# A change to a kernel

A Trainium2 kernel in raw Bass. Each change is traced through the code before it is run; then its result is given, and at the end why.

## The inputs

From the reference program:

~~~python
kernel_name = 'mk_gnn_preln_d4_gnn_r8_81ebe8'
~~~

The reference program's inputs, by name, type and shape:

~~~text
x: float32 [12500, 64]
src: int32 [212500]
dst: int32 [212500]
edge_attr_64: float32 [212500, 64]
edge_weight: float32 [212500]
L0_gnn_weight: float32 [16, 64]
L0_gnn_gamma: float32 [64]
L0_gnn_beta: float32 [64]
L1_gnn_weight: float32 [64, 64]
L1_gnn_bias: float32 [64]
L2_gnn_W1: float32 [64, 64]
L2_gnn_b1: float32 [64]
L2_gnn_W2: float32 [64, 64]
L2_gnn_b2: float32 [64]
L3_gnn_u: float32 [16, 64]
L3_gnn_W1a: float32 [128, 64]
L3_gnn_g1a: float32 [64]
L3_gnn_b1a: float32 [64]
L3_gnn_W1b: float32 [64, 64]
L3_gnn_g1b: float32 [64]
L3_gnn_b1b: float32 [64]
L3_gnn_W2a: float32 [192, 64]
L3_gnn_g2a: float32 [64]
L3_gnn_b2a: float32 [64]
L3_gnn_W2b: float32 [64, 64]
L3_gnn_g2b: float32 [64]
L3_gnn_b2b: float32 [64]
~~~

## The kernel

This version passes the check below. Parts that the changes do not touch are left out, as marked.

~~~python
from contextlib import ExitStack
import concourse.bass as bass
from concourse import mybir
F32 = mybir.dt.float32
BF16 = mybir.dt.bfloat16
I32 = mybir.dt.int32
I16 = mybir.dt.int16
ALU = mybir.AluOpType
ACT = mybir.ActivationFunctionType
AX = mybir.AxisListType.X
ENG = mybir.EngineType
P = 128
N = 12500
E = 212500
D = 64
NB = -(-N // P)
NP = NB * P
LAST = N - (NB - 1) * P
NT = -(-E // P)
VALID = E - (NT - 1) * P
CH = 16
RING = 128
CHUNKS = RING // CH
UNIT = RING
TP = -(-NT // UNIT) * UNIT
# ... lines 26 to 30 left out
KC = -(-KS // P)
TS = 1760
GRAN = 4
# ... lines 34 to 38 left out
GROUPS_D = 576
assert GROUPS_D * P * GRAN >= E + (GRAN - 1) * NB * NB + GRAN * NB * (P - 1)
TD = GROUPS_D * GRAN
TSX = -(-TS // P) * P
BLANK_ROW = TS * P
AIMED = 660
KD = -(-AIMED // P)
PARTS = 3 * D
ROW2 = PARTS // 2 + 2
ROW3 = D
# ... lines 49 to 55 stand in the diff
ROWA = D + 1
BODY = 160
BODIES = TS // BODY
CB = 8
DEEP = 5
# ... lines 61 to 67 left out
BANK_COUNT = 8
BANK = 512
SPARE = NB + 2
BUCKETS = NB + 1
RW = D + 1
# ... lines 73 to 75 left out
SB = 16
Q = NB // 2
GP = 7
GROUPS = Q // GP
EPS = 1e-5
ACT_BUCKETS = 60
SHRUNK = 1 - 2.0 ** -17
BOTH = 2 * SPARE * RW
# ... lines 84 to 89 stand in the diff
class Memory:
    pass
SERIAL = []
def new_semaphore(nc, name):
    SERIAL.append(name)
    return nc.alloc_semaphore(name=f"{name}_{len(SERIAL)}")
def sems(nc, *names):
    return {n: new_semaphore(nc, n) for n in names}
def ring(nc, name, n):
    return [new_semaphore(nc, f"{name}{i}_") for i in range(n)]
def node_rows(ap, lo, hi):
    return ap[lo * P:hi * P, :].rearrange("(b p) f -> p b f", p=P)
def allocate(nc, ctx):
    def sb(name, shape, dt=F32):
        return ctx.enter_context(nc.sbuf_tensor(name, shape, dt))
# ... lines 105 to 108 left out
    arena = sb("arena", [P, ARENA])
    m.both = arena[:, 0:BOTH]
# ... lines 111 to 113 left out
    m.work = arena[:, BOTH + EXT + NODE:BOTH + EXT + 2 * NODE]
    half = SPARE * D
# ... lines 116 to 122 left out
    at = BANK_COUNT * 3 * RW
# ... lines 124 to 129 left out
    at = SPARE * PARTS // 2
# ... lines 131 to 142 left out
    at = NB * (PARTS + 1)
# ... lines 144 to 146 left out
    m.ring_attr = arena[:, at:at + 3 * 3 * CB * ROWA]
    at += 3 * 3 * CB * ROWA
    m.onehot2 = arena[:, at:at + SB * P].bitcast(BF16).rearrange("p (c h f s) -> p c h f s", c=2, f=P, s=CB)
    at += SB * P
    attr_onehot = arena[:, at:at + CB * P // 2]
# ... lines 152 to 161 stand in the diff
    m.fourth_ring = arena[:, at + 5 * CB * REC_ATTR:at + 5 * CB * REC_ATTR + 40 * RW]
    assert at + 5 * CB * REC_ATTR + 40 * RW <= top
    m.onehot8 = m.work[:, 0:4 * CB * P].rearrange("p (c s f) -> p c s f", c=4, s=CB)
    m.together = (m.ext[:, 0:GP * P], m.ext[:, GP * P:2 * GP * P])
# ... lines 166 to 172 stand in the diff
    m.dst_sorted = tables[:, at:at + TSX]
    at += TSX
    m.lanes_sorted = tables[:, at:at + TSX // 2].bitcast(BF16)
    at += TSX // 2
    m.numbers16 = tables[:, at:at + CB * P // 2].bitcast(BF16).rearrange("p (f s) -> p f s", s=CB)
    at += CB * P // 2
    m.lanes_target = tables[:, at:at + TD // 2].bitcast(BF16)
    at += TD // 2
    m.granule = tables[:, at:at + AIMED].bitcast(I32)
# ... lines 182 to 184 left out
    free = at + 2 * AIMED
    assert free + AIMED <= 4 * TP
    m.group_ends = m.granule_no
    m.group_steps = tables[:, at - TD // 2:at - TD // 2 + AIMED * 3 // 2].bitcast(BF16).rearrange("p (k n) -> p k n", n=3)
    assert AIMED * 3 <= TD
# ... lines 190 to 197 stand in the diff
    m.target_block, m.target_bank, m.target_row = m.plan[0:1, 0:KD * P], m.plan[64:65, 0:KD * P], m.plan[0:1, KD * P:2 * KD * P]
    assert 2 * KD * P <= KC * P
    m.tiles_upto = sb("tiles_upto", [P, NB], I32)
    m.last_tile = sb("last_tile", [P, NB], I32)
    m.target_upto = sb("target_upto", [P, NB], I32)
    m.attr_upto = sb("attr_upto", [P, NB], I32)
    m.blank_record = sb("blank_record", [P, REC])
    m.sorted_i = sb("sorted_i", [P, 2, KT], I32)
    m.idx = sb("idx", [P, RING], I32)
# ... lines 207 to 214 stand in the diff
    m.row = {n: sb(f"row_{n}", [P, D]) for n in ROWS}
    m.valid, m.twice, m.u0 = sb("valid", [P, 1]), sb("twice", [P, 1]), sb("u0", [D, 1])
    m.share = sb("share", [P, 1])
    m.zero = sb("zero", [P, P])
    m.ident = sb("ident", [P, P])
    m.upto = sb("upto", [P, P])
# ... lines 221 to 228 stand in the diff
    m.block_base = sb("block_base", [P, SPARE])
    m.block_part = sb("block_part", [P, SPARE])
    m.dout = sb("degree_out", [P, NB])
    m.din = sb("degree_in", [P, NB])
# ... lines 233 to 239 left out
    m.banks = ctx.enter_context(nc.psum_tensor("banks", [P, 8 * 512], F32))
    m.psum = [m.banks[:, i * 512:(i + 1) * 512] for i in range(8)]
# ... lines 242 to 247 left out
    m.expanded3 = dram("expanded3", (TS * P + GRAN, ROW3))
    m.sorted = dram("sorted_edges", (TSS * P, REC))
    m.table = dram("node_table", (NP, D))
    return m
def constants(nc, m):
    with ExitStack() as ctx:
        s = sems(nc, "iotas", "blank")
        block = ctx.enter_context(nc.Block())
# ... lines 256 to 292 left out
def plan_edges(nc, m, a):
    with ExitStack() as ctx:
        s = sems(nc, "src_in", "dst_in", "ew_in", "flat_in", "ends_in", "x_in", "numbers", "rows16", "rows_out",
                 "keys", "tiles", "plan_out", "plan_in", "narrow", "bias", "less", "less_act", "halved", "hist",
                 "summed", "tiles_of", "upto_known", "blank", "lane", "ended", "rows", "filled", "loaded", "u_done")
        sb = lambda name, shape, dt=F32: ctx.enter_context(nc.sbuf_tensor(name, shape, dt))
# ... lines 299 to 302 left out
        rows_i = sb("rows_i", [P, 3, KC], I32)
# ... lines 304 to 310 left out
        at = lambda n: m.both[:, n * TP:(n + 1) * TP]
        src_i, dst_i, wide, lane_i, junk = (at(n) for n in range(5))
# ... lines 313 to 316 left out
        sums = flat[:, TP:2 * TP].bitcast(I32)
# ... lines 318 to 322 left out
        block = ctx.enter_context(nc.Block())
# ... lines 324 to 337 left out
            sp.wait_ge(s["tiles"], 5)
# ... lines 339 to 419 left out
            rows("tiles")
# ... lines 421 to 455 left out
            v.tensor_copy(blk, ended[:, :]).then_inc(s["rows"], 1)
            dve.wait_ge(s["rows"], 1)
            v.tensor_scalar(bank, blk, BANK_COUNT - 1, None, ALU.bitwise_and).then_inc(s["rows"], 1)
# ... lines 459 to 465 left out
        def _(pe):
            pe.wait_ge(s["loaded"], 16 * LOADS)
            nc.tensor.matmul(m.psum[3][:, 0:1], m.wu[:, :], m.u0[:, :], start=True, stop=True).then_inc(s["u_done"], 1)
            pe.wait_ge(s["hist"], 1)
            nc.tensor.matmul(m.psum[1][0:NB, 0:1], hist[:, 0:NB], m.ones[:, 0:1], start=True, stop=True).then_inc(s["summed"], 1)
            pe.wait_ge(s["tiles_of"], 4)
            nc.tensor.matmul(m.psum[2][:, 0:BUCKETS], wide_tiles[0:NB, :], m.upto[0:NB, 0:BUCKETS], start=True, stop=True
                             ).then_inc(s["summed"], 1)
# ... lines 474 to 478 left out
        to = h if table is None else centred
# ... lines 480 to 482 left out
        block = ctx.enter_context(nc.Block())
# ... lines 484 to 529 left out
            def _(sp):
                for n, part in enumerate(halves):
                    sp.wait_ge(s["normed"], n + 1)
                    sp.dma_start(table[:, part, :], to[:, part, :]).then_inc(s["kept"], 16)
                sp.wait_ge(s["kept"], 32)
BANKS = ((0, 4), (4, GP))
def group_of(array, group, lo=0, hi=GP, width=D):
    stride = array.shape[2]
    flat = array.rearrange("p b f -> p (b f)")
    part = flat[:, bass.ds(group * (GP * 2 * stride) + lo * 2 * stride, (hi - lo) * 2 * stride)]
    return part.rearrange("p (b f) -> p b f", f=stride)[:, :, 0:width]
def after(u, n=0):
# ... lines 542 to 544 left out
def in_pairs(engine, units, body, lead=None):
# ... lines 546 to 558 left out
    rows = to.rearrange("p (b f) -> p b f", f=D)
# ... lines 560 to 562 left out
def node_product(nc, m, sources, weight, put, rows=None, low_beyond=False):
    with ExitStack() as ctx:
        s = sems(nc, "brought", "turned", "columns", "product", "put", "partial", "low", "kept")
        block = ctx.enter_context(nc.Block())
        @block.gpsimd
        def _(pool):
            def body(i, n):
                g = 2 * i + n
                pool.wait_ge(s["turned"], two_before(g))
                settle(pool)
                bring(nc, pool, sources, g, m.together[n]).then_inc(s["brought"], 1)
            pool.sem_inc(s["turned"], 4)
            in_pairs(pool, GROUPS, body)
# ... lines 576 to 599 left out
        def _(act):
            def body(i, n):
                g = 2 * i + n
                act.wait_ge(s["product"], two_before(g))
                for b, (lo, hi) in enumerate(BANKS):
                    act.wait_ge(s["turned"], after(g, b + 1))
                    nc.scalar.activation(m.turned[n][:, lo * P:hi * P], m.psum[n * 2 + b][:, 0:(hi - lo) * P],
                                         ACT.Copy).then_inc(s["columns"], 1)
            act.sem_inc(s["product"], 4)
            in_pairs(act, GROUPS, body)
        @block.vector
        def _(dve):
            def body(i, n):
                g = 2 * i + n
                for b, (lo, hi) in enumerate(BANKS):
                    dve.wait_ge(s["product"], after(g, b + 1))
                    put(dve, s["partial"], g, b, m.psum[4 + n * 2 + b][:, 0:(hi - lo) * P]
                        .rearrange("p (b f) -> p b f", f=D)).then_inc(s["put"], 1)
# ... lines 618 to 645 left out
    lo, hi = BANKS[b]
# ... lines 647 to 651 left out
        lo, hi = BANKS[b]
        has_edge = m.din[:, bass.ds(g * (2 * GP) + 2 * lo, 2 * (hi - lo))].unsqueeze(2).to_broadcast([P, 2 * (hi - lo), D])
        part = group_of(to, g, lo, hi)
# ... lines 655 to 658 left out
def settle(engine):
    engine.nop(nofuse=True)
def run_values(nc, engine, ap, most):
    _, values = nc.values_load_multi_w_load_instructions(
        ap, engines=(engine,), min_val=0, max_val=most, skip_runtime_bounds_check_because="the plan bounds them")
    return values
# ... lines 665 to 668 left out
def scatter_by_source(nc, m, a):
    with ExitStack() as ctx:
        s = sems(nc, "blank", "onehot", "z", "z_added", "cleared", "opened", "seeded", "marked", "ranked", "placed", "moved", "idx",
                 "scaled", "row", "hid", "counted", "below", "held")
        rec_attr = ring(nc, "rec_attr", 2)
        rows_in = ring(nc, "rows_in", CHUNKS)
        attr_in = ring(nc, "attr_in", 2)
# ... lines 676 to 678 left out
        block = ctx.enter_context(nc.Block())
        out = m.out_ring.rearrange("p (s f) -> p s f", f=REC)
        zero16 = m.zero[:, :].bitcast(BF16)
        attr_tiles = a["attr_t"].rearrange("p (t f) -> p t f", f=D)
        half = RING // 2
        rank, upto_block = m.psum[4][:, 0:BUCKETS], m.psum[7][:, 0:BUCKETS]
        QUAD = 4
# ... lines 686 to 735 left out
            v.tensor_copy(rank, m.counters[:, :]).then_inc(s["blank"], 1)
# ... lines 737 to 739 left out
            v.sem_inc(s["idx"], 2)
            v.sem_inc(s["onehot"], EARLY)
# ... lines 742 to 767 left out
                    v.scalar_tensor_tensor(m.idx[:, to:to + CH], lane, float(TSS), tile, ALU.mult, ALU.add).then_inc(s["idx"], 1)
# ... lines 769 to 855 left out
            act.sem_inc(s["row"], PAIRS_EARLY)
# ... lines 857 to 913 left out
        s = sems(nc, "blank", "lanes", "targets", "rest", "lo", "onehot", "room", "summed", "copied", "evacuated", "halfway", "whole")
        rec_in = ring(nc, "rec_in", DEEP)
        block = ctx.enter_context(nc.Block())
        chunks = BODY // SB
        assert chunks % DEEP == 0
        width = 3 * RW
        early = DEEP * SB
# ... lines 921 to 924 left out
        tiles = lambda c: slice(c % DEEP * SB, c % DEEP * SB + SB)
        value = lambda c, n: rings[:, n, tiles(c), 0:RW]
        part = lambda c, n: upper[:, n, tiles(c), 0:RW, 1]
# ... lines 928 to 939 left out
                        sp.sem_inc(s["room"], CB)
# ... lines 941 to 946 left out
            v.tensor_copy(m.numbers16[:, :, :], m.iota_row[:, :].unsqueeze(2).to_broadcast([P, P, CB])).then_inc(s["blank"], 1)
            v.sem_inc(s["rest"], 1)
            dve.wait_ge(s["blank"], 2)
            v.sem_inc(s["evacuated"], BANK_COUNT)
# ... lines 951 to 956 left out
                    v.tensor_copy(lanes.unsqueeze(2), rings[:, 0, tiles(c), REC_LANE:REC_LANE + 1]).then_inc(s["lanes"], 1)
                    v.tensor_copy(m.dst_sorted[:, bass.ds(n * SB, SB)].unsqueeze(2), rings[:, 0, tiles(c), REC_DST:REC_DST + 1]
                                  ).then_inc(s["targets"], 1)
                    v.tensor_tensor(value(c, 1), value(c, 0), part(c, 0), ALU.subtract).then_inc(s["rest"], 1)
# ... lines 961 to 966 left out
                    v.tensor_tensor(value(c, 2), value(c, 1), part(c, 1), ALU.subtract).then_inc(s["lo"], 1)
        @block.tensor
        def _(pe):
            pe.sem_inc(s["summed"], early)
# ... lines 971 to 989 left out
            act.sem_inc(s["whole"], BANK_COUNT)
# ... lines 991 to 1006 left out
                g.tensor_tensor(sums[:, b, :], hi, mid, ALU.add).then_inc(s["halfway"], 1)
                pool.wait_ge(s["halfway"], b + 1)
                g.tensor_tensor(sums[:, b, :], sums[:, b, :], lo, ALU.add).then_inc(s["whole"], 1)
            pool.wait_ge(s["whole"], BANK_COUNT + NB)
            g.tensor_copy(m.dout[:, :].unsqueeze(2), sums[:, :, D:RW])
def plan_targets(nc, m):
    with ExitStack() as ctx:
        s = sems(nc, "made", "turned", "numbers", "stored", "back", "clear", "known", "picked", "chosen")
        sb = lambda name, shape, dt=F32: ctx.enter_context(nc.sbuf_tensor(name, shape, dt))
        at = lambda n: m.both[0:NB, n * SPARE:n * SPARE + BUCKETS]
        whole = lambda n: m.both[:, n * SPARE:n * SPARE + BUCKETS]
        upto, held, held_i, q, sources, targets, ends, shift = (at(n) for n in range(8))
        table = m.both[0:BUCKETS, 8 * SPARE:10 * SPARE]
        wide, before, junk = m.both[0:NB, 10 * SPARE:10 * SPARE + P], whole(12), whole(13)
        group_no, block_of, row_of = (m.both[:, 14 * SPARE + n * KD:14 * SPARE + (n + 1) * KD] for n in range(3))
        rows_i = m.both[:, 15 * SPARE:15 * SPARE + 3 * KD].bitcast(I32).rearrange("p (r c) -> p r c", r=3)
        first, steps = whole(17), whole(18)
        wide_at = lambda n: m.both[:, 20 * SPARE + n * AIMED:20 * SPARE + (n + 1) * AIMED]
        known, picks, rest, base = wide_at(0)[0:BUCKETS, :], wide_at(1)[0:BUCKETS, :], wide_at(2)[0:BUCKETS, :], wide_at(3)
        steps_of = lambda n: m.group_steps[0:BUCKETS, :, n]
        half = AIMED // 2
        need, need_f, start = (m.both[0:NB, 16 * SPARE + n:16 * SPARE + n + 1] for n in range(3))
        counts = m.psum[7][0:NB, 0:BUCKETS]
        block = ctx.enter_context(nc.Block())
        @block.vector
        def _(dve):
            v = nc.vector
            made = 0
            def link(ins):
                nonlocal made
                ins.then_inc(s["made"], 1)
                made += 1
                dve.wait_ge(s["made"], made)
# ... lines 1040 to 1075 left out
            dve.wait_ge(s["numbers"], 1)
# ... lines 1077 to 1082 left out
            link(v.tensor_copy(steps[:, 0:1], first[:, 0:1]))
            link(v.tensor_tensor(steps[:, 1:NB], first[:, 1:NB], first[:, 0:NB - 1], ALU.subtract))
            for c in range(KD):
                link(v.scalar_tensor_tensor(junk[:, 0:NB], before[:, 0:NB], group_no[:, c:c + 1], steps[:, 0:NB], ALU.is_le, ALU.mult,
                                            accum_out=row_of[:, c:c + 1]))
# ... lines 1088 to 1095 stand in the diff
            dve.wait_ge(s["known"], 16)
            link(v.tensor_copy(rest, known.bitcast(I32)))
            v.tensor_scalar(picks, rest, m.lane_no[0:BUCKETS, :], None, ALU.is_equal).then_inc(s["picked"], 1)
            dve.wait_ge(s["chosen"], 4)
            dve.wait_ge(s["numbers"], 2)
# ... lines 1101 to 1108 left out
        def _(pe):
# ... lines 1110 to 1118 left out
            for n in range(4):
                nc.tensor.matmul(m.psum[n][0:BUCKETS, 0:half], table[:, n // 2 * SPARE:n // 2 * SPARE + BUCKETS],
                                 picks[:, n % 2 * half:(n % 2 + 1) * half], start=True, stop=True).then_inc(s["chosen"], 1)
        @block.gpsimd
        def _(pool):
            nc.gpsimd.iota(group_no, pattern=[[P, KD]], base=0, channel_multiplier=1,
                           allow_small_or_imprecise_dtypes=True).then_inc(s["numbers"], 1)
            nc.gpsimd.iota(base, pattern=[[P, AIMED]], base=0, channel_multiplier=0,
                           allow_small_or_imprecise_dtypes=True).then_inc(s["numbers"], 1)
# ... lines 1128 to 1138 left out
def split_parts(nc, m, with_lanes):
    with ExitStack() as ctx:
        s = sems(nc, "high", "rest", "middle", "low", "lanes", "lanes_out", "stored", "blank")
        work = m.work[:, 0:NB * D].rearrange("p (b f) -> p b f", f=D)
        rest = m.h[:, :, 0:D]
        part = lambda n, rows: m.parts[:, rows, n * D:(n + 1) * D]
        halves = (slice(0, NB // 2), slice(NB // 2, NB))
        lane_rows = m.lane_rows.rearrange("p c t -> p (c t)")[:, 0:TSX]
        QUAD = BANK
        block = ctx.enter_context(nc.Block())
# ... lines 1149 to 1154 left out
                v.tensor_tensor(rest[:, rows, :], work[:, rows, :], part(0, rows), ALU.subtract).then_inc(s["rest"], 1)
# ... lines 1156 to 1173 left out
            def _(pe):
                for n in range(0, TSX, P):
                    done = nc.tensor.matmul(m.psum[n // QUAD][:, n % QUAD:n % QUAD + P], m.lanes_sorted[:, n:n + P], m.ident16[:, :],
                                            start=True, stop=True)
                    if (n + P) % QUAD == 0 or n + P == TSX:
                        done.then_inc(s["lanes"], 1)
            @block.sync
            def _(sp):
                sp.wait_ge(s["lanes_out"], -(-TSX // QUAD))
                sp.dma_start(m.lanes_dram.rearrange("(k t p) -> t k p", t=P, p=P), lane_rows.rearrange("t (k p) -> t k p", p=P)
                             ).then_inc(s["stored"], 16)
                sp.wait_ge(s["stored"], 16)
def expand_by_source(nc, m, layer):
    with ExitStack() as ctx:
        s = sems(nc, "blank", "turned", "expanded", "put_act", "put_dve", "dst", "summed", "added", "row", "reached", "found", "taken", "zeros")
# ... lines 1189 to 1200 left out
        FOUND = 2 * PARTS
# ... lines 1202 to 1315 left out
        def _(pe):
            parts = m.parts.rearrange("p b f -> p (b f)")
            with pe.Fori(0, BODIES) as i:
                for c in range(chunks):
                    n = i * chunks + c
                    pe.wait_ge(s["turned"], n + 1)
                    for u in range(4):
# ... lines 1323 to 1333 left out
                        for j in range(4):
                            done = nc.tensor.matmul(quad[:, 2 * u + j // 2, j % 2 * PARTS:(j % 2 + 1) * PARTS],
                                                    m.turned16[:, c % 2, (4 * u + j) * P:(4 * u + j + 1) * P],
                                                    parts[:, bass.ds(numbers[4 * (u % 2) + j] * PARTS, PARTS)], start=True, stop=True)
                        if layer == 2 and u % 2:
                            for e in range(SET // 2):
# ... lines 1340 to 1342 left out
                                done = nc.tensor.matmul(quad[:, 2 * u + 1, FOUND + 3 * e:FOUND + 3 * e + 3],
# ... lines 1344 to 1348 left out
        def _(act):
            a = nc.scalar
            def body(i, first):
                for c in range(chunks):
# ... lines 1353 to 1355 left out
                    for u in range(4):
                        if layer == 3:
                            act.wait_ge(s["added"], n * 4 + u + 1 + 4)
                            rows = out[:, c % 5, 4 * u:4 * u + 4, :]
                            a.activation(rows, rows, ACT.Relu).then_inc(s["row"], 1)
                        elif u % 2 == 0:
                            act.wait_ge(s["expanded"], n * 4 + u + 1 + 2 * 4)
                            a.activation(rows_of(out16, c, u)[:, :, :, 0:PARTS],
                                         quad[:, 2 * u:2 * u + 2, 0:2 * PARTS].rearrange("p k (t f) -> p k t f", f=PARTS),
                                         ACT.Copy).then_inc(s["put_act"], 1)
# ... lines 1366 to 1369 left out
        if layer == 2:
            @block.gpsimd
            def _(pool):
                def body(i, first):
                    for c in range(chunks):
                        if not first or c >= 5:
                            pool.wait_ge(stored[c % 5], i * (chunks // 5 * 16) + c // 5 * 16)
                        settle(pool)
                        nc.gpsimd.tensor_copy(m.row_out[:, c % 5, :, ROW2 - 1:ROW2],
                                              m.dst_sorted[:, bass.ds((i * chunks + c) * SB, SB)].unsqueeze(2)).then_inc(s["dst"], 1)
# ... lines 1380 to 1382 left out
                pool.wait_ge(s["reached"], TS // SB * SET)
                nc.gpsimd.iota(m.granule_no, pattern=[[P, AIMED]], base=0, channel_multiplier=1,
                               allow_small_or_imprecise_dtypes=True).then_inc(s["found"], 1)
def sum_by_target(nc, m, a, layer):
# ... lines 1387 to 1393 stand in the diff
        block = ctx.enter_context(nc.Block())
        width = PARTS + 1 if layer == 2 else PARTS
        groups = SB // GRAN
        early = deep * SB
        sums = m.sums2 if layer == 2 else m.sums3
        onehot = m.onehot2 if layer == 2 else m.onehot3
        gram = m.psum[7][0:D, 0:D]
# ... lines 1401 to 1404 left out
        total = m.work.rearrange("p (b f) -> p b f", f=RW)
# ... lines 1406 to 1408 left out
        ring3 = m.ring3.rearrange("p (n s f) -> p n s f", n=3, f=D)
        ring3_16 = m.ring3.bitcast(BF16).rearrange("p (n s f a) -> p n s f a", n=3, f=D, a=2)
        row = ROW2 if layer == 2 else ROW3
        rows = m.expanded2 if layer == 2 else m.expanded3
        tiles = lambda c: slice(c % deep * SB, c % deep * SB + SB)
        value = lambda c, n: ring3[:, n, tiles(c), :]
        part = lambda c, n: ring3_16[:, n, tiles(c), :, 1]
        AIM = 4
        aims = 8
        aimed = lambda c: slice(c % aims * groups, c % aims * groups + groups)
# ... lines 1419 to 1422 left out
        def _(sp):
            attrs = a["attr_t"]
            size = GRAM_TILES * D
# ... lines 1426 to 1428 left out
            with sp.Fori(0, BODIES_D) as i:
                for c in range(BODY_D):
# ... lines 1431 to 1445 left out
                    last = bounded_values(nc, ENG.SP, m.target_block[:, bass.ds(n * groups + groups - 1, 1)], NB)[0]
# ... lines 1447 to 1463 left out
            def aim(n, c):
                v.tensor_copy(m.idx[:, aimed(c)], m.granule[:, bass.ds(n * groups, groups)]).then_inc(s["aimed"], 1)
# ... lines 1466 to 1526 left out
        def _(pe):
            pe.sem_inc(s["grammed"], 3 if layer == 2 else 2)
            pe.sem_inc(s["summed"], early)
            with pe.Fori(0, BODIES_D) as i:
                for c in range(BODY_D):
# ... lines 1532 to 1546 left out
                    if layer == 3:
                        pe.wait_ge(attr_in[c % 2], i * (BODY_D // 2 * 16) + c // 2 * 16 + 16)
                        for e in range(GRAM_TILES):
                            rows_ = m.gram_ring[c % 2][:, e * D:(e + 1) * D]
                            done = nc.tensor.matmul(gram, rows_, rows_, start=False, stop=False, skip_group_check=True)
                        done.then_inc(s["grammed"], 1)
                        continue
                    for half in range(2):
# ... lines 1555 to 1557 left out
                        for j in range(CB):
                            to = m.banks[:, bass.ds(banks[2 * half + j // GRAN] + FIRST_ATTR, PARTS)].rearrange("p (n f) -> p n f", n=3)
                            done = nc.tensor.matmul(to, m.onehot_attr[u % 2][:, :, j], attr16[:, u % 3, :, j, 0:D, 1],
# ... lines 1561 to 1563 left out
        def _(act):
            a_ = nc.scalar
            for b in range(NB):
                if b % 8 == 0:
                    ends = bounded_values(nc, ENG.Activation, m.target_upto[0:1, b:min(b + 8, NB)], TD)
                    if layer == 2:
                        attr_ends = bounded_values(nc, ENG.Activation, m.attr_upto[0:1, b:min(b + 8, NB)], TD // CB)
                act.wait_ge(s["summed"], ends[b % 8] + early)
                if layer == 2:
                    act.wait_ge(s["grammed"], attr_ends[b % 8] + 3)
                settle(act)
                bank = b % TARGET_BANKS * BANK
                a_.activation(sums[:, b, :], m.banks[:, bank:bank + width], ACT.Copy).then_inc(s["copied"], 1)
                if layer == 2:
                    if b >= 2:
                        act.wait_ge(attr_out[b % 2], b // 2 * 16)
                    a_.activation(m.attr_parts[b % 2], m.banks[:, bank + FIRST_ATTR:bank + used], ACT.Copy).then_inc(s["attr_copied"], 1)
                    act.wait_ge(s["attr_copied"], b + 1)
                    act.dma_start(m.attr_sums[:, b * PARTS:(b + 1) * PARTS], m.attr_parts[b % 2]).then_inc(attr_out[b % 2], 16)
                act.wait_ge(s["copied"], b + 1)
                a_.activation(m.banks[:, bank:bank + used], m.zero[:, 0:1].to_broadcast([P, used]), ACT.Copy).then_inc(s["evacuated"], 1)
            if layer == 2:
                for done in attr_out:
                    act.wait_ge(done, NB // 2 * 16)
        @block.gpsimd
        def _(pool):
            with pool.Fori(0, BODIES_D) as i:
                for c in range(BODY_D):
                    n = i * BODY_D + c
                    pool.wait_ge(s["aimed"], n + 1)
                    for g in range(groups):
                        pool.wait_ge(s["summed"], n * SB + g * GRAN + GRAN)
                        settle(pool)
# ... lines 1597 to 1602 stand in the diff
    with ExitStack() as ctx:
        s = sems(nc, "blank", "taken", "onehot", "summed", "added", "sum", "message", "gram_done", "copied", "aimed")
        rec_in = ring(nc, "rec_in", 5)
        block = ctx.enter_context(nc.Block())
        GRAM = 4
        lanes, scale = m.psum[7][:, 0:P], m.psum[7][:, P:P + D]
        hid_of = lambda n: m.psum[5 + n % 2][:, :].rearrange("p (s f) -> p s f", f=D)
        SLOTS = 5 * CB
# ... lines 1611 to 1615 left out
        tiles = lambda c: slice(c % 5 * CB, c % 5 * CB + CB)
# ... lines 1617 to 1619 left out
        def _(sp):
            with sp.Fori(0, BODIES) as i:
                for c in range(chunks):
                    sp.wait_ge(s["sum"], i * BODY + c * CB + CB)
                    settle(sp)
                    sp.dma_start(rec[:, tiles(c), :], records[:, bass.ds(i * BODY + c * CB, CB), 0:REC_ATTR]).then_inc(rec_in[c % 5], 16)
        @block.vector
        def _(dve):
# ... lines 1628 to 1630 left out
            v.memset(m.sums, 0.0).then_inc(s["blank"], 1)
            v.memset(slots[:, :, D:RW], 1.0).then_inc(s["blank"], 1)
            v.tensor_copy(lanes, m.iota_row[:, :]).then_inc(s["copied"], 1)
            v.tensor_copy(scale, m.scale_row[:, 0:D]).then_inc(s["copied"], 1)
            dve.wait_ge(s["copied"], 2)
            def aim(n, c):
                v.tensor_copy(m.idx[:, tiles(c)], m.dst_sorted[:, bass.ds(n * CB, CB)]).then_inc(s["aimed"], 1)
# ... lines 1638 to 1689 left out
        def _(act):
            with act.Fori(0, BODIES) as i:
                for j in range(BODY):
                    act.wait_ge(s["sum"], ahead(i * BODY + j, SLOTS))
                    row = slots[:, j % SLOTS, 0:D]
                    nc.scalar.activation(row, row, ACT.Relu).then_inc(s["message"], 1)
            act.wait_ge(s["gram_done"], 1)
            nc.scalar.activation(m.gram[:, 0:RW], m.psum[GRAM][0:D, 0:RW], ACT.Copy)
# ... lines 1698 to 1708 left out
def bounded_values(nc, engine, ap, most):
    _, values = nc.values_load_multi_w_load_instructions(ap, engines=(engine,), min_val=0, max_val=most)
    return values
# ... lines 1712 to 1758 left out
        def _(pool):
            def body(i, n):
                u, g, t = place(i, n)
                pool.wait_ge(s["turned"], two_before(u))
                settle(pool)
                bring(nc, pool, terms[t][0], g, m.together[n]).then_inc(s["brought"], 1)
            pool.sem_inc(s["turned"], 4)
            in_pairs(pool, units, body)
# ... lines 1767 to 1817 left out
            def _(dve):
                for g in range(GROUPS):
                    for b in range(len(BANKS)):
                        take_stats(nc, dve, to, m, g, b, s["put" if terms[0][1] is not None else "columns"], after(g, b + 1))
# ... lines 1822 to 1842 left out
            def body(i, n):
                g = 2 * i + n
                for b, (lo, hi) in enumerate(BANKS):
                    act.wait_ge(s["product"], after(g, b + 1))
                    settle(act)
                    nc.scalar.activation(to[:, bass.ds(g * (GP * P) + lo * P, (hi - lo) * P)],
                                         m.psum[n * 2 + b][:, 0:(hi - lo) * P],
                                         ACT.Copy if bias is None else ACT.Identity, **kw).then_inc(s["put"], 1)
# ... lines 1851 to 1859 left out
            def _(dve):
                for g in range(GROUPS):
                    for b in range(len(BANKS)):
                        take_stats(nc, dve, to, m, g, b, s["put"], after(g, b + 1))
# ... lines 1864 to 1869 left out
            def _(pool):
                def body(i, n):
                    g = 2 * i + n
                    pool.wait_ge(s["turned"], two_before(g))
                    settle(pool)
                    nc.gpsimd.tensor_copy(m.together[n], frm[:, bass.ds(g * (GP * P), GP * P)]).then_inc(s["brought"], 1)
                pool.sem_inc(s["turned"], 4)
                in_pairs(pool, GROUPS, body)
        else:
            @block.scalar
            def _(act):
                def body(i, n):
                    g = 2 * i + n
                    act.wait_ge(s["turned"], two_before(g))
                    settle(act)
                    nc.scalar.activation(m.together[n], frm[:, bass.ds(g * (GP * P), GP * P)], norm,
                                         bias=m.col["shift"][:, :], scale=m.col["scale"][:, :]).then_inc(s["brought"], 1)
                act.sem_inc(s["turned"], 4)
                in_pairs(act, GROUPS, body)
        if out is not None:
            @block.sync
            def _(sp):
                for g in range(GROUPS):
                    lo, hi = 2 * GP * g, min(2 * GP * (g + 1), NB - 1)
                    sp.wait_ge(s["put"], after(g, 2))
                    sp.dma_start(node_rows(out, lo, hi), m.x[:, lo:hi, :]).then_inc(s["stored"], 16)
                sp.dma_start(out[(NB - 1) * P:N, :], m.x[0:LAST, NB - 1, :]).then_inc(s["stored"], 16)
                sp.wait_ge(s["stored"], 16 * (GROUPS + 1))
# ... lines 1898 to 1911 left out
        def _(dve):
            def body(i, n):
                g = 2 * i + n
                for b, (lo, hi) in enumerate(BANKS):
                    dve.wait_ge(s["turned"], after(g, b + 1))
                    x = group_of(m.x, g, lo, hi)
                    nc.vector.tensor_tensor(x, x, m.psum[n * 2 + b][:, 0:(hi - lo) * P].rearrange("p (b f) -> p b f", f=D),
                                            ALU.add).then_inc(s["put"], 1)
            in_pairs(dve, GROUPS, body)
# ... lines 1921 to 1954 left out
        def _(pe):
            for n, at in enumerate((2, 7)):
                pe.wait_ge(s["step"], at)
                nc.tensor.matmul(m.psum[n][:, 0:1], m.fold[:, :], c[0], start=True, stop=True).then_inc(s["folded"], 1)
        @block.scalar
        def _(act):
            act.wait_ge(s["step"], 8)
            nc.scalar.activation(c[4], c[3], ACT.Sqrt).then_inc(s["rooted"], 1)
# ... lines 1963 to 1982 left out
        def _(act):
            act.wait_ge(s["step"], 2)
            nc.scalar.activation(m.stat2[:, :], m.stat[:, :], ACT.Sqrt).then_inc(s["rooted"], 1)
# ... lines 1986 to 1989 left out
    def link(ins):
        nonlocal n
        ins.then_inc(s["step"], 1)
        n += 1
        dve.wait_ge(s["step"], n)
# ... lines 1995 to 2018 left out
        def _(sp):
            for g in range(GROUPS):
                if g >= 2:
                    sp.wait_ge(s["attr_summed"], g - 1)
                sp.dma_start(attr_parts[g % 2], m.attr_sums[:, g * size:(g + 1) * size]).then_inc(attr_in[g % 2], 16)
# ... lines 2024 to 2064 left out
            def body(i, n):
                g = 2 * i + n
                pool.wait_ge(s["group"], g + 1)
                settle(pool)
                nc.gpsimd.tensor_copy(m.counted[n].rearrange("p (b f) -> p b f", f=RW),
                                      group_of(m.h, g, width=RW)).then_inc(s["brought"], 1)
# ... lines 2071 to 2098 left out
        def _(act):
            act.wait_ge(s["step"], 5)
            nc.scalar.activation(m.small[:, 3 * D:4 * D], m.small[:, D:2 * D], ACT.Sqrt).then_inc(s["rooted"], 1)
def norm_of_edge_output(nc, m):
    with ExitStack() as ctx:
# ... lines 2104 to 2108 left out
        def _(dve):
# ... lines 2110 to 2122 left out
            sums = m.both[:, 0:NB * RW].rearrange("p (b f) -> p b f", f=RW)[:, :, 0:D]
# ... lines 2124 to 2126 left out
        def _(pe):
            nc.tensor.matmul(m.psum[0][0:D, 0:D], m.gram[:, 0:D], w[0:D, 0:D], start=True, stop=True).then_inc(s["formed"], 1)
            pe.wait_ge(s["widened"], 1)
            nc.tensor.matmul(m.psum[1][:, 0:D], wide_sum, w[0:D, 0:D], start=True, stop=True).then_inc(s["products"], 1)
            pe.wait_ge(s["squares"], 1)
            nc.tensor.matmul(m.psum[2][:, 0:D], m.ones[0:D, :], prod, start=True, stop=True).then_inc(s["products"], 1)
        @block.scalar
        def _(act):
            act.wait_ge(s["step"], 5)
            nc.scalar.activation(m.small[:, 3 * D:4 * D], m.small[:, D:2 * D], ACT.Sqrt).then_inc(s["rooted"], 1)
def gnn_stack(nc, a, out):
    with ExitStack() as ctx:
        m = allocate(nc, ctx)
        first = m.sums[:, 0:NB * RW].rearrange("p (b f) -> p b f", f=RW)
        second = m.both[:, SPARE * RW:SPARE * RW + NB * D].rearrange("p (b f) -> p b f", f=D)
        support = m.support[:, 0:NB * D].rearrange("p (b f) -> p b f", f=D)
        work = m.work[:, 0:NB * D]
# ... lines 2144 to 2163 left out
        with nc.cleanup_on_exit():
            sum_by_target(nc, m, a, 2)
            finish_second_layer(nc, m)
            layer_norm(nc, m, table=m.table.rearrange("(p b) f -> p b f", p=P))
# ... lines 2168 to 2174 stand in the diff
        with nc.cleanup_on_exit():
            layer_norm(nc, m)
            norm_of_edge_input(nc, m)
            node_product(nc, m, [m.h], m.w["l3_h"], put_shifted_rows(nc, m, work.rearrange("p (b f) -> p b f", f=D)),
# ... lines 2179 to 2188 left out
def kernel(**inputs):
# ... lines 2190 to 2224 left out
    row, col = np.meshgrid(place, place, indexing="ij")
# ... lines 2226 to 2233 left out
~~~

## The check

Each version is built for the chip and then run in the instruction-level simulator with its race detector on. The run must end, and the outputs must be finite and agree with the reference within bounds. A version can fail by a data race, a semaphore race, a deadlock, NaN or inf, wrong values, a read of memory that it has not written, or a refusal by the build. The simulator fills memory that was never written with NaN and refuses most reads of bytes that still belong to an earlier tile. The race detector takes semaphore waits and drains, with what follows from them, as order. Queue order serves between TensorE's matmuls and transposes, except in the row-tile case below; on another engine it does not order a compute instruction's write after an earlier compute instruction's read, whatever the distance. It also counts as data races, when nothing orders them, two engines on one PSUM bank and 32-partition quadrant, reads included; two matmuls from different row tiles of one tiling mode into one bank and quadrant; and two Pool instructions in which different Q7 cores both read or both write the same 16 partitions, the cores being counted from each operand's start partition. A wait on an engine's compute instruction covers its earlier compute instructions. Most reads of SBUF or PSUM bytes last written under another tensor's name are refused, padding included.

## Change 1, to the kernel above

~~~diff
--- before.py
+++ after.py
@@ -49,7 +49,8 @@
 BODY_D = 24
 BODIES_D = GROUPS_D // GRAN // BODY_D
 GRAM_TILES = 12
-TARGET_BANKS = 7
+TARGET_BANKS = 4
+DEEP3 = 4
 GRAM_TP = GROUPS_D // GRAN * GRAM_TILES
 ROWS_N = GRAM_TP * P
 assert ROWS_N >= E + (GRAN - 1) * NB + 2 * GRAN * P
@@ -84,6 +85,7 @@
 EXT = 3644
 NODE = NB * RW
 ARENA = 31104
+SCRATCH = 4 * P + 2 * P + 2 * SPARE + 4 * SPARE
 WEIGHTS = ("hamilton", "l1", "l2a", "l2b", "l3_h", "l3_b", "l3_x", "l3_agg", "l3_out")
 VECTORS = ("gamma", "beta", "l2_b1", "l2_b2", "l3_u", "g2a", "b2a", "g2b", "b2b", "scale", "shift")
 ROWS = ("l1_bias", "g1a", "b1a", "g1b", "b1b")
@@ -152,10 +154,8 @@
     assert at + CB * P // 2 <= ARENA
     at = NB * PARTS
     m.sums3 = arena[:, 0:at].rearrange("p (b f) -> p b f", f=PARTS)
-    m.ring3 = arena[:, at:at + 9 * SB * D]
-    at += 9 * SB * D
-    m.onehot3 = arena[:, at:at + SB * P].bitcast(BF16).rearrange("p (c h f s) -> p c h f s", c=2, f=P, s=CB)
-    assert at + SB * P <= ARENA
+    m.ring3 = arena[:, at:at + 3 * DEEP3 * SB * D]
+    assert at + 3 * DEEP3 * SB * D <= ARENA
     m.sums = m.both[:, 0:SPARE * RW]
     at = SPARE * RW
     m.fourth_recs = arena[:, at:at + 5 * CB * REC_ATTR]
@@ -166,7 +166,7 @@
     m.turned = (m.ext[:, 2 * GP * P:3 * GP * P], m.ext[:, 3 * GP * P:4 * GP * P])
     m.signs, m.wu = m.ext[:, TP:TP + P], m.ext[0:D, TP + P:TP + 2 * P]
     m.counted = (m.ext[:, 0:2 * GP * RW], m.ext[:, 2 * GP * RW:4 * GP * RW])
-    tables = sb("edge_tables", [P, 4 * TP])
+    tables = sb("edge_tables", [P, 4 * TP + SCRATCH])
     m.ew, m.bucket = tables[:, 0:TP], tables[:, TP:2 * TP]
     m.pack = tables[:, 2 * TP:4 * TP].rearrange("p (t a) -> p t a", a=2)
     at = 0
@@ -190,8 +190,11 @@
     m.onehot_attr = [part.bitcast(BF16).rearrange("p (f s) -> p f s", s=CB) for part in (attr_onehot, tables[:, free:free + CB * P // 2])]
     m.attr_parts = [tables[:, TSX + n * PARTS:TSX + (n + 1) * PARTS] for n in range(2)]
     m.lanes_attr = tables[:, TSX + 2 * PARTS:TSX + 2 * PARTS + 2 * CB // 2].bitcast(BF16).rearrange("p (c s) -> p c s", c=2)
-    m.gram_ring = [tables[:, free:free + GRAM_TILES * D], tables[:, TSX:TSX + GRAM_TILES * D]]
-    assert free + GRAM_TILES * D <= 4 * TP and GRAM_TILES * D <= TSX // 2
+    at += AIMED
+    m.onehot3 = tables[:, at:at + SB * P].bitcast(BF16).rearrange("p (c h f s) -> p c h f s", c=2, f=P, s=CB)
+    at += SB * P
+    m.gram_ring = [tables[:, at:at + GRAM_TILES * D], tables[:, TSX:TSX + GRAM_TILES * D]]
+    assert at + GRAM_TILES * D <= 4 * TP + SCRATCH and GRAM_TILES * D <= TSX // 2
     m.plan = sb("target_plan", [P, KC * P], I32)
     m.sorted_block = m.plan[96:97, :]
     m.sorted_bank = m.plan[32:33, :]
@@ -207,8 +210,15 @@
     m.place = sb("place", [P, 2 * CH])
     m.place_i = [sb(f"place_i{i}", [P, CH], I32) for i in range(3)]
     m.counters = sb("counters", [P, BUCKETS])
-    m.onehot = sb("onehot", [P, 4, P])
-    m.junk = sb("junk", [P, 2, P])
+    at = 4 * TP
+    m.onehot = tables[:, at:at + 4 * P].rearrange("p (a f) -> p a f", f=P)
+    at += 4 * P
+    m.junk = tables[:, at:at + 2 * P].rearrange("p (a f) -> p a f", f=P)
+    at += 2 * P
+    m.marks = tables[:, at:at + 2 * SPARE].bitcast(BF16).rearrange("p (a f) -> p a f", f=SPARE)
+    at += 2 * SPARE
+    m.below = tables[:, at:at + 4 * SPARE].bitcast(BF16).rearrange("p (a f) -> p a f", f=SPARE)
+    assert at + 4 * SPARE == 4 * TP + SCRATCH
     m.gram = sb("gram", [D, RW])
     m.turned_gram = sb("turned_gram", [P, RW])
     m.scale_row, m.shift_row = sb("scale_row", [P, 2 * D]), sb("shift_row", [P, 2 * D])
@@ -221,8 +231,6 @@
     m.upto16, m.from16, m.ident16, m.iota16 = (sb(f"{n}16", [P, P], BF16) for n in ("upto", "from", "ident", "iota"))
     m.base16 = sb("base16", [P, SPARE], BF16)
     m.lane_no = sb("lane_no", [P, 1])
-    m.marks = sb("marks", [P, 4, SPARE], BF16)
-    m.below = sb("below", [P, 8, SPARE], BF16)
     m.ones = sb("ones", [P, P])
     m.fold = sb("fold_halves", [P, P])
     m.iota_row = sb("iota_row", [P, P])
@@ -1088,8 +1096,7 @@
             link(v.scalar_tensor_tensor(row_of, group_no, float(GRAN * P), row_of, ALU.mult, ALU.add))
             link(v.tensor_scalar(rows_i[:, 2, :], row_of, float(ROWS_N - GRAN * P), None, ALU.min))
             link(v.tensor_copy(rows_i[:, 0, :], block_of))
-            link(v.tensor_scalar(rows_i[:, 1, :], rows_i[:, 0, :], 147.0, None, ALU.mult))
-            link(v.tensor_scalar(rows_i[:, 1, :], rows_i[:, 1, :], 10, None, ALU.arith_shift_right))
+            link(v.tensor_scalar(rows_i[:, 1, :], rows_i[:, 0, :], 2, None, ALU.arith_shift_right))
             link(v.scalar_tensor_tensor(rows_i[:, 1, :], rows_i[:, 1, :], -float(TARGET_BANKS), rows_i[:, 0, :], ALU.mult, ALU.add))
             link(v.tensor_scalar(rows_i[:, 1, :], rows_i[:, 1, :], float(BANK), None, ALU.mult))
             v.sem_inc(s["stored"], 1)
@@ -1387,7 +1394,7 @@
     with ExitStack() as ctx:
         s = sems(nc, "blank", "known", "lanes", "rest", "lo", "onehot", "aimed", "room", "summed", "copied", "evacuated",
                  "grammed", "halfway", "whole", "kept", "attr_lanes", "attr_rest", "attr_lo", "attr_onehot", "attr_copied")
-        deep = 3
+        deep = 3 if layer == 2 else DEEP3
         rec_in = ring(nc, "rec_in", deep)
         attr_in = ring(nc, "attr_in", 3 if layer == 2 else 2)
         attr_out = ring(nc, "attr_out", 2)
@@ -1597,6 +1604,169 @@
                         at = (c % deep * SB + g * GRAN) * row
                         to = (ring2 if layer == 2 else m.ring3)[:, at:at + GRAN * row]
                         nc.gpsimd.indirect_dma_start(to, None, rows,
+                                                     bass.IndirectOffsetOnAxis(ap=m.idx[:, c % aims * groups + g:c % aims * groups + g + 1], axis=0)
+                                                     ).then_inc(rec_in[c % deep], 16)
+def sum_messages_by_target(nc, m, a):
+    with ExitStack() as ctx:
+        s = sems(nc, "blank", "rest", "lo", "onehot", "aimed", "room", "summed", "copied", "evacuated",
+                 "grammed", "halfway", "whole", "kept", "high", "middle")
+        deep = DEEP3
+        rec_in = ring(nc, "rec_in", deep)
+        attr_in = ring(nc, "attr_in", 2)
+        block = ctx.enter_context(nc.Block())
+        width = PARTS
+        groups = SB // GRAN
+        early = deep * SB
+        sums, onehot = m.sums3, m.onehot3
+        gram = m.psum[0][0:D, PARTS:PARTS + D]
+        numbers = m.psum[1][:, PARTS:PARTS + P]
+        copies = lambda n, half: m.psum[TARGET_BANKS + 2 * n + half]
+        copied = lambda n: m.banks[:, (TARGET_BANKS + 2 * n) * BANK:(TARGET_BANKS + 2 * n + 2) * BANK].rearrange("p (s f) -> p s f", f=D)
+        total = m.work.rearrange("p (b f) -> p b f", f=RW)
+        ring3 = m.ring3.rearrange("p (n s f) -> p n s f", n=3, f=D)
+        ring3_16 = m.ring3.bitcast(BF16).rearrange("p (n s f a) -> p n s f a", n=3, f=D, a=2)
+        row, rows = ROW3, m.expanded3
+        tiles = lambda c: slice(c % deep * SB, c % deep * SB + SB)
+        value = lambda c, n: ring3[:, n, tiles(c), :]
+        AIM = 4
+        aims = 8
+        aimed = lambda c: slice(c % aims * groups, c % aims * groups + groups)
+        assert BODY_D % deep == 0 and BODY_D % aims == 0
+        @block.sync
+        def _(sp):
+            attrs = a["attr_t"]
+            size = GRAM_TILES * D
+            with sp.Fori(0, BODIES_D) as i:
+                for c in range(BODY_D):
+                    n = i * BODY_D + c
+                    sp.wait_ge(s["grammed"], n + 1)
+                    settle(sp)
+                    sp.dma_start(m.gram_ring[c % 2], attrs[:, bass.ds(n * size, size)]).then_inc(attr_in[c % 2], 16)
+                    last = bounded_values(nc, ENG.SP, m.target_block[:, bass.ds(n * groups + groups - 1, 1)], NB)[0]
+                    sp.wait_ge(s["evacuated"], last + 1)
+                    sp.sem_inc(s["room"], 1)
+            sp.wait_ge(s["whole"], 1)
+            sp.dma_start(m.h[:, :, 0:D], m.table.rearrange("(p b) f -> p b f", p=P)).then_inc(s["kept"], 16)
+            sp.wait_ge(s["kept"], 16)
+        @block.vector
+        def _(dve):
+            v = nc.vector
+            v.memset(m.banks[:, :], 0.0).then_inc(s["blank"], 1)
+            dve.wait_ge(s["blank"], 1)
+            v.tensor_copy(numbers, m.iota_row[:, :]).then_inc(s["blank"], 1)
+            v.sem_inc(s["rest"], 1)
+            dve.wait_ge(s["blank"], 2)
+            v.sem_inc(s["evacuated"], TARGET_BANKS)
+            def aim(n, c):
+                v.tensor_copy(m.idx[:, aimed(c)], m.granule[:, bass.ds(n * groups, groups)]).then_inc(s["aimed"], 1)
+            for c in range(AIM):
+                aim(c, c)
+            with dve.Fori(0, BODIES_D) as i:
+                for c in range(BODY_D):
+                    n = i * BODY_D + c
+                    dve.wait_ge(s["high"], n + 1)
+                    aim(n + AIM, c + AIM)
+                    v.tensor_tensor(value(c, 1), value(c, 0), copied(0), ALU.subtract).then_inc(s["rest"], 1)
+                    dve.wait_ge(s["summed"], n * SB + SB + early - 2 * SB)
+                    lanes = m.lanes_target[:, bass.ds(n * SB, SB)]
+                    v.tensor_tensor(onehot[:, c % 2, :, :, :], numbers.unsqueeze(1).unsqueeze(3).to_broadcast([P, SB // CB, P, CB]),
+                                    lanes.rearrange("p (h s) -> p h s", s=CB).unsqueeze(2).to_broadcast([P, SB // CB, P, CB]),
+                                    ALU.is_equal).then_inc(s["onehot"], 1)
+                    dve.wait_ge(s["middle"], n + 1)
+                    v.tensor_tensor(value(c, 2), value(c, 1), copied(1), ALU.subtract).then_inc(s["lo"], 1)
+            dve.wait_ge(s["evacuated"], TARGET_BANKS + NB)
+            dve.wait_ge(s["summed"], early + TD)
+            dve.wait_ge(s["grammed"], 2 + BODIES_D * BODY_D)
+            v.tensor_tensor(total[:, :, 0:D], sums[:, :, 0:D], sums[:, :, D:2 * D], ALU.add).then_inc(s["halfway"], 1)
+            dve.wait_ge(s["halfway"], 1)
+            v.tensor_tensor(total[:, :, 0:D], total[:, :, 0:D], sums[:, :, 2 * D:PARTS], ALU.add).then_inc(s["whole"], 1)
+            v.tensor_copy(m.gram[:, 0:D], gram)
+        @block.tensor
+        def _(pe):
+            pe.sem_inc(s["grammed"], 2)
+            pe.sem_inc(s["summed"], early)
+            pe.wait_ge(s["blank"], 2)
+            def copy(c, part, to):
+                for half in range(2):
+                    first = c % deep * SB + half * CB
+                    done = nc.tensor.matmul(copies(to, half).rearrange("p (s f) -> p s f", f=D), m.ident16[:, :],
+                                            ring3_16[:, part, first:first + CB, :, 1], start=True, stop=True)
+                return done
+            def high(i, c):
+                uses = BODY_D // deep
+                pe.wait_ge(rec_in[c % deep], i * (uses * 16 * groups) + c // deep * (16 * groups) + 16 * groups)
+                pe.wait_ge(s["rest"], i * BODY_D + c + 1)
+                copy(c, 0, 0).then_inc(s["high"], 1)
+            def middle(i, c):
+                n = i * BODY_D + c
+                pe.wait_ge(s["rest"], n + 2)
+                pe.wait_ge(s["lo"], n)
+                copy(c, 1, 1).then_inc(s["middle"], 1)
+            def sums_of(i, c, banks, half):
+                n = i * BODY_D + c
+                if half == 0:
+                    pe.wait_ge(s["room"], n + 1)
+                    pe.wait_ge(s["onehot"], n + 1)
+                    pe.wait_ge(s["lo"], n + 1)
+                    settle(pe)
+                for j in range(half * CB, half * CB + CB):
+                    to = m.banks[:, bass.ds(banks[j // GRAN], width)].rearrange("p (n f) -> p n f", n=3)
+                    nc.tensor.matmul(to, onehot[:, c % 2, j // CB, :, j % CB], ring3_16[:, :, c % deep * SB + j, :, 1],
+                                     start=False, stop=False, skip_group_check=True).then_inc(s["summed"], 1)
+            def gram_of(i, c):
+                pe.wait_ge(attr_in[c % 2], i * (BODY_D // 2 * 16) + c // 2 * 16 + 16)
+                for e in range(GRAM_TILES):
+                    rows_ = m.gram_ring[c % 2][:, e * D:(e + 1) * D]
+                    done = nc.tensor.matmul(gram, rows_, rows_, start=False, stop=False, skip_group_check=True)
+                done.then_inc(s["grammed"], 1)
+            def banks_of(n):
+                return run_values(nc, ENG.PE, m.target_bank[:, bass.ds(n * groups, groups)], (TARGET_BANKS - 1) * BANK)
+            def body(i, first, last):
+                for c in range(BODY_D):
+                    n = i * BODY_D + c
+                    if first and c == 0:
+                        high(i, c)
+                        middle(i, c)
+                        gram_of(i, c)
+                        high(i, c + 1)
+                        continue
+                    banks = banks_of(n - 1)
+                    sums_of(i, c - 1, banks, 0)
+                    middle(i, c)
+                    sums_of(i, c - 1, banks, 1)
+                    gram_of(i, c)
+                    if not last or c + 1 < BODY_D:
+                        high(i, c + 1)
+            body(0, True, False)
+            with pe.Fori(1, BODIES_D - 1) as i:
+                body(i, False, False)
+            body(BODIES_D - 1, False, True)
+            banks = banks_of(TD // SB - 1)
+            for half in range(2):
+                sums_of(BODIES_D - 1, BODY_D - 1, banks, half)
+        @block.scalar
+        def _(act):
+            a_ = nc.scalar
+            for b in range(NB):
+                if b % 8 == 0:
+                    ends = bounded_values(nc, ENG.Activation, m.target_upto[0:1, b:min(b + 8, NB)], TD)
+                act.wait_ge(s["summed"], ends[b % 8] + early)
+                settle(act)
+                bank = b % TARGET_BANKS * BANK
+                a_.activation(sums[:, b, :], m.banks[:, bank:bank + width], ACT.Copy).then_inc(s["copied"], 1)
+                act.wait_ge(s["copied"], b + 1)
+                a_.activation(m.banks[:, bank:bank + width], m.zero[:, 0:1].to_broadcast([P, width]), ACT.Copy).then_inc(s["evacuated"], 1)
+        @block.gpsimd
+        def _(pool):
+            with pool.Fori(0, BODIES_D) as i:
+                for c in range(BODY_D):
+                    n = i * BODY_D + c
+                    pool.wait_ge(s["aimed"], n + 1)
+                    for g in range(groups):
+                        pool.wait_ge(s["summed"], n * SB + g * GRAN + GRAN)
+                        settle(pool)
+                        at = (c % deep * SB + g * GRAN) * row
+                        nc.gpsimd.indirect_dma_start(m.ring3[:, at:at + GRAN * row], None, rows,
                                                      bass.IndirectOffsetOnAxis(ap=m.idx[:, c % aims * groups + g:c % aims * groups + g + 1], axis=0)
                                                      ).then_inc(rec_in[c % deep], 16)
 def gather_by_source(nc, m):
@@ -2168,7 +2338,7 @@
             split_parts(nc, m, False)
             expand_by_source(nc, m, 3)
         with nc.cleanup_on_exit():
-            sum_by_target(nc, m, a, 3)
+            sum_messages_by_target(nc, m, a)
             columns_of(nc, m, [([by_source, m.h], m.w["l2a"])], columns_in_both, ACT.Relu, m.col["l2_b1"])
             product_of_columns(nc, m, columns_in_both, m.w["l2b"], columns_in_h, m.col["l2_b2"])
             add_columns(nc, m, columns_in_h)
~~~

### Trace

**Step 1. Hunks.**
- Constants: `TARGET_BANKS` 7 to 4 and a new `DEEP3 = 4`. `SCRATCH` is added, in fp32 columns.
- Arena: `m.ring3` grows from 9·SB·D to 12·SB·D and `m.onehot3` leaves the arena.
- `edge_tables` grows by `SCRATCH`. `onehot3` and the first `gram_ring` slot move into it.
- `m.onehot`, `m.junk`, `m.marks` and `m.below` become views of the tables' tail, and their own tensors go.
- `plan_targets`: the division by 7 becomes a shift by 2.
- `sum_by_target`: `deep` depends on the layer.
- New `sum_messages_by_target`: `gram` in bank 0, `numbers` in bank 1, copies in banks 4 to 7. It has new semaphores `high` and `middle`.
- `gnn_stack` calls the new function for layer 3.

**Step 2. Space.** NB = 98, SPARE = 100 and NT = 1661, so TP = 1664. SCRATCH = 512 + 256 + 200 + 400 = 1368 columns, or 5472 bytes. The removed tensors held 2048 + 1024 + 800 + 1600 = 5472 bytes. The growth is zero. Arena: 98·192 = 18816, plus 12·16·64 = 12288, gives 31104, exactly `ARENA`.

**Step 3. Does `onehot3` overwrite the live `granule`?** TSX = 1792, then 896, 512 and 1152 bring `at` to 4352 at `granule`. Lines 182 to 184 are left out, but `free = at + 2 * AIMED` and `group_steps` at `at - TD // 2` fit `at` still being 4352. `at += AIMED` gives 5012, so `onehot3` is 5012 to 7060 and the gram slot is 7060 to 7828, under 8024. `granule` ends at 5012. The second gram slot stays in the old `dst_sorted` area. The scratch views serve the earlier planning and scatter phases, and all carry the same tensor name. No overlap shows in the printed lines.

**Step 4. Bank arithmetic.** For block 5, 5 >> 2 = 1 and 5 − 4 = 1, so the bank offset is 512. Block 97 gives 24, then 97 − 96 = 1. ACT uses `b % TARGET_BANKS * BANK`, which agrees. An arithmetic shift on an I32 operand was already in the removed pair, so its form is not new.

**Step 5. Can the new pipeline deadlock?** Pool waits `summed` ≥ n·16 + g·4 + 4, and `early` is 64, so chunks 0 to 3 are gathered at once.
- PE runs `high(0)` with `rest` ≥ 1, supplied by DVE's `sem_inc`. DVE sees `high` = 1 and makes `rest` 2.
- `middle(0)` needs `rest` ≥ 2 and `lo` ≥ 0. DVE's one-hot 0 needs `summed` ≥ 48, which 64 meets. Then `middle` = 1 lets it write `lo` 1.
- `gram_of(0)` needs the first attr DMA, and `grammed` starts at 2 while SP needs 1.
- `high(1)` needs `rest` ≥ 2, which is met. At c = 1, `sums_of(0)` needs `room` 1, `onehot` 1 and `lo` 1, all available.
- Middle trip n = 50: one-hot 50 needs `summed` ≥ 64 + 784, meaning chunks 0 to 48 are summed. PE sums 48 in trip 49. No cycle.
- Last: `high` is skipped after chunk 143 and the tail sums chunk 143. `summed` reaches 64 + 2304, as DVE awaits. `grammed` reaches 2 + 144.

The counts balance.

**Step 6. Copy banks 4 to 7.** `high(n)` rewrites banks 4 and 5 after `rest` ≥ n + 1, which is DVE's read for chunk n − 1. `middle(n)` rewrites 6 and 7 after `lo` ≥ n, the matching read. DVE reads them after `high` and `middle`. Each subtraction takes one PSUM input and one SBUF input, and each matmul writes 512 columns in one bank. These four banks are ordered.

**Step 7. May the one-hot read of bank 1 meet other engines?** `numbers = m.psum[1][:, PARTS:PARTS + P]` lies in bank 1, columns 192 to 319, all partitions. Bank 1 is also a target bank for blocks 1, 5, 9 and so on. DVE's one-hot n follows
`dve.wait_ge(s["summed"], n * SB + SB + early - 2 * SB)`, covering sums only through chunk n − 2. PE's `sums_of(n − 1)` waits
`pe.wait_ge(s["onehot"], n + 0)` in effect: its own n is the earlier chunk, so it asks for one-hots 0 to n − 1. It also needs `lo(n − 1)`, which precedes one-hot n on DVE. Nothing orders the sums of chunk n − 1 against one-hot n.

Numbers: a block averages about 17 tiles before padding, so bank 1 is filled within the first few chunks. Take chunk 2 as one holding block 1. One-hot 3 waits for `summed` through chunk 1, while PE in trip 3 runs `sums_of(2)` into bank 1. `high(3)`, on which one-hot 3 depends, was issued at the end of trip 2, before those sums. The later `middle(3)` sits between the halves and orders DVE's `lo`, not its one-hot. The DVE read and the PE write share a bank and all quadrants. The disjoint columns do not help: the Trainium skill's PSUM page says same-bank, same-quadrant accesses collide at different addresses too, reads included.

**Step 8. ACT against DVE and PE.** ACT copies block b and then zeroes columns 0 to 191 of its bank, waiting only on `summed` and `copied`. For block 1 this is bank 1, and one-hots of following chunks read `numbers` there with no wait on `evacuated` inside the loop. That pair is unordered as well.

For block 0 it is bank 0, partitions 0 to 127. `gram = m.psum[0][0:D, PARTS:PARTS + D]` is written every chunk by `gram_of`, whose only wait is `attr_in[c % 2]`. Once `summed` reaches `ends[0] + early`, ACT reads and then writes bank 0 while PE goes on to the next `gram_of`. `room` waits on `evacuated` only for the block that a chunk will fill, four blocks later, and is waited on in `sums_of`, not in `gram_of`. SP's use of `grammed` restrains the DMA, not ACT. The old function had its gram in `m.psum[7]`, outside its seven target banks; this separation is gone.

**Step 9. Do values suffer?** The zeroing leaves columns 192 and up alone and `start=False` accumulates onto zeroed banks, so the sums would stay finite in a serial order. `total` is formed after all evacuations. The fault is one of concurrent access.

**Step 10. Remaining places.** Layer 2 keeps its structure with four banks, and its deciding attr lines are partly left out. The SP tail waits `whole` before refilling `m.h`.

**Step 11. Weighing.** Space, bank numbering and semaphore counts hold. The two parked regions in target banks 0 and 1 are used by PE, DVE and ACT without order, on nearly every block turnover. The forecast is a data race reported as a PSUM bank conflict in the layer 3 target sums, first between ACT's evacuation of bank 0 and a gram matmul, or between a one-hot read of bank 1 and sums there.

Verdict before the run: it fails with a data race (chance of passing: 8 in 100).

### Result

The version failed with a data race.

~~~text
PsumBankConflict: PSUM bank conflict (core 0): DVE READ(banks) and the earlier PE WRITE(banks) both use PSUM bank 1, partitions 0-31, and nothing orders them: the earlier instruction is PE instruction #18517 and engine DVE is only synchronized with PE instructions through #18509.
Prior Instruction I-45435 :  PE Matmult out=[dt.float32@banks_set:R[PE_tmp_45430][[4096, 128], [1, 192]]] in=[dt.bfloat16@arena_set+40577:[[62208, 128], [8192, 3], [2, 64]], dt.bfloat16@edge_tables_set+12079:[[16048, 128], [8, 128]]] start_tensor_calc=False stop_tensor_calc=False tile_size=(128, 128) tile_position=(0, 0)  update:S[summed_283]++1
Current Instruction I-44726 : DVE TensorTensor out=[dt.bfloat16@edge_tables_set+10024:[[16048, 128], [1, 2048]]] in=[dt.float32@banks_set+704:[[4096, 128], [0, 2], [1, 128], [0, 8]], dt.bfloat16@edge_tables_set:R[DVE_tmp_44731][[16048, 128], [8, 2], [0, 128], [1, 8]]] op=AluOpType.is_equal  update:S[onehot_280]++1
~~~

## Trying a fix

Step 7 found it: DVE's one-hot I-44726 reads `banks` at 704 (512 + 192), while PE's #18517 writes bank 1; DVE is synchronized through #18509. Step 8's gram in bank 0 is the same slip. Both need space outside the target banks: `iota_row` and a freed eighth bank.

~~~diff
--- before.py
+++ after.py
@@ -50,5 +50,5 @@
 BODIES_D = GROUPS_D // GRAN // BODY_D
 GRAM_TILES = 12
-TARGET_BANKS = 4
+TARGET_BANKS = 3
 DEEP3 = 4
 GRAM_TP = GROUPS_D // GRAN * GRAM_TILES
@@ -1097,5 +1097,6 @@
             link(v.tensor_scalar(rows_i[:, 2, :], row_of, float(ROWS_N - GRAN * P), None, ALU.min))
             link(v.tensor_copy(rows_i[:, 0, :], block_of))
-            link(v.tensor_scalar(rows_i[:, 1, :], rows_i[:, 0, :], 2, None, ALU.arith_shift_right))
+            link(v.tensor_scalar(rows_i[:, 1, :], rows_i[:, 0, :], 171.0, None, ALU.mult))
+            link(v.tensor_scalar(rows_i[:, 1, :], rows_i[:, 1, :], 9, None, ALU.arith_shift_right))
             link(v.scalar_tensor_tensor(rows_i[:, 1, :], rows_i[:, 1, :], -float(TARGET_BANKS), rows_i[:, 0, :], ALU.mult, ALU.add))
             link(v.tensor_scalar(rows_i[:, 1, :], rows_i[:, 1, :], float(BANK), None, ALU.mult))
@@ -1619,6 +1620,6 @@
         early = deep * SB
         sums, onehot = m.sums3, m.onehot3
-        gram = m.psum[0][0:D, PARTS:PARTS + D]
-        numbers = m.psum[1][:, PARTS:PARTS + P]
+        gram = m.psum[7][0:D, 0:D]
+        numbers = m.iota_row[:, :]
         copies = lambda n, half: m.psum[TARGET_BANKS + 2 * n + half]
         copied = lambda n: m.banks[:, (TARGET_BANKS + 2 * n) * BANK:(TARGET_BANKS + 2 * n + 2) * BANK].rearrange("p (s f) -> p s f", f=D)
@@ -1654,7 +1655,5 @@
             v.memset(m.banks[:, :], 0.0).then_inc(s["blank"], 1)
             dve.wait_ge(s["blank"], 1)
-            v.tensor_copy(numbers, m.iota_row[:, :]).then_inc(s["blank"], 1)
             v.sem_inc(s["rest"], 1)
-            dve.wait_ge(s["blank"], 2)
             v.sem_inc(s["evacuated"], TARGET_BANKS)
             def aim(n, c):
@@ -1686,5 +1685,5 @@
             pe.sem_inc(s["grammed"], 2)
             pe.sem_inc(s["summed"], early)
-            pe.wait_ge(s["blank"], 2)
+            pe.wait_ge(s["blank"], 1)
             def copy(c, part, to):
                 for half in range(2):
~~~

Targets use banks 0 to 2, copies 3 to 6 and the gram 7, while the one-hot reads SBUF, so neither parked region meets an evacuation. `blank` now reaches only 1, which both waits ask. 171·b >> 9 equals b // 3 up to 98. Three banks could deadlock only if four blocks met in one 16-tile chunk; about 17 tiles a block makes that unlikely. Left-out layer 2 lines and faults hidden behind the first remain the risk. Chance of passing: 80 in 100.

The patched version passed the check.

The check reported no further fault behind the first; on a chip the patched program was not run. It does not test the `gram` move alone. The patch cures the fault: each shared region leaves the target banks, and no wait is added. It gives up one target bank, for layer 2 as well, the shift by 2, and the one-hot's table in PSUM.

## Why change 1 failed

The check's rule is that two engines on one bank and quadrant are a data race when nothing orders them, even at disjoint columns; the Trainium skill's PSUM page has the chip's: two engines may not touch one bank and quadrant at once, even at disjoint columns. Before the change, layer 3's `gram` was kept apart by its place in `m.psum[7]`, outside the seven target banks. On a chip, an overlap raises `PSUM_COLLISION` and can corrupt the read; not run.

The trace in hindsight. Step 7 decided it: same pair, bank and missing order; its chunk 2 was only an example. The message's ring offset 40577 gives tile 23, so a chunk with c % 4 = 1.

Step 1 is false in "the first `gram_ring` slot move into it": that slot already lay in `tables`. Step 3 is false in "stays in the old `dst_sorted` area": it starts at column TSX = 1792, in `lanes_sorted`. Its "No overlap shows in the printed lines" is false too: with `at` at 4352, `free` is 5672, so `onehot3` (5012 to 7060) covers the second `onehot_attr` view (5672 to 6184). The new layer 3 function does not use that view, and the message does not concern it.

Step 3's base rested on left-out lines; the message's 10024 / 2 = 5012 and 16048 / 2 = 8024 confirm it.

Step 8's faults, ACT against `gram` in bank 0 and against `numbers` in bank 1, are unreported but follow from the code. The patched version has neither.

Step 11 is false in "on nearly every block turnover": only blocks with b % 4 of 0 or 1 turn over in banks 0 and 1, which is 50 of the 98.

To carry over. When a change parks a constant or an accumulator in spare columns of a PSUM bank that other engines fill or evacuate, check that waits, or what follows from them, order each access to that bank and quadrant against every access there by another engine, since disjoint columns give no protection.
